# A change to a kernel

A Trainium2 kernel in Tile. Each change is traced through the code before it is run; then its result is given, and at the end why.

## The inputs

The reference program's inputs, by name, type and shape:

~~~text
L0_attn_x: float32 [8, 512, 128]
L0_attn_W_attn: float32 [128, 384]
L0_attn_W_proj: float32 [128, 128]
L0_ffn_router_w: float32 [128, 8]
L0_ffn_w1: float32 [8, 128, 512]
L0_ffn_w2: float32 [8, 512, 128]
L0_c: float32 [8, 128]
L0_wmod: float32 [128, 768]
L1_attn_w_in: float32 [128, 384]
L1_attn_w_gate: float32 [128, 256]
L1_attn_b_gate: float32 [256]
L1_attn_amplitudes: float32 [16, 21]
L1_attn_sharpness: float32 [16, 21]
L1_attn_offsets: float32 [16, 21]
L1_ffn_g1: float32 [128]
L1_ffn_Wq: float32 [128, 128]
L1_ffn_Wdkv: float32 [128, 64]
L1_ffn_Wuk: float32 [64, 128]
L1_ffn_Wuv: float32 [64, 128]
L1_ffn_Wo: float32 [128, 128]
L1_ffn_g2: float32 [128]
L1_ffn_gate_w: float32 [128, 8]
L1_ffn_w1: float32 [8, 128, 256]
L1_ffn_w2: float32 [8, 256, 128]
L1_c: float32 [8, 128]
L1_wmod: float32 [128, 768]
~~~

## The kernel

This version passes the check below. Parts that the changes do not touch are left out, as marked.

~~~python
# ... lines 1 to 4 stand in the diff
from concourse import mybir
from concourse.masks import make_identity
from concourse._compat import with_exitstack
F32 = mybir.dt.float32
F32R = mybir.dt.float32r
BF16 = mybir.dt.bfloat16
I32 = mybir.dt.int32
U32 = mybir.dt.uint32
AF = mybir.ActivationFunctionType
ALU = mybir.AluOpType
AX = mybir.AxisListType
PSUM = bass.MemoryType.PSUM
DRAM = bass.MemoryType.DRAM
B, T, D = 8, 512, 128
P = 128
NB = T // P
HS = 8
NH = 16
NL = 64
NIT = 6
NE0, F0 = 8, 512
NE1, F1 = 8, 256
CAP = B * T // NE0
LAT = 64
NK = 21
class Ring:
    def __init__(self, items):
        self.items, self.n = items, 0
    def next(self):
# ... lines 34 to 41 stand in the diff
    def setup(self, first=0):
        nc, tc, ctx = self.nc, self.tc, self.ctx
        self.cp = cp = ctx.enter_context(tc.tile_pool(name="cp", bufs=1))
        self.dr = dr = ctx.enter_context(tc.tile_pool(name="dr", bufs=1, space=DRAM))
        self.ident = cp.tile([P, P], F32, name="ident")
        make_identity(nc, self.ident)
        self.mhalf = cp.tile([P, NB], F32, name="mhalf")
        nc.gpsimd.memset(self.mhalf, -0.5)
        self.cmask = cp.tile([P, 4], F32, name="cmask")
        nc.vector.tensor_reduce(
            self.cmask,
            self.ident.rearrange("p (r c) -> p c r", c=4),
            AX.X,
            ALU.add,
        )
        self.heads = cp.tile([NH, P], F32, name="heads")
        nc.vector.tensor_reduce(
            self.heads.rearrange("h (g d) -> h g d", d=HS),
            self.ident[:NH, :NH].unsqueeze(2).unsqueeze(3).to_broadcast([NH, NH, HS, 1]),
            AX.X,
            ALU.add,
        )
        self.first = first
        self.xd = [self.A["L0_attn_x"]] + [dr.tile([B, T, D], F32, name=f"x{n}d") for n in range(1, 4)] + [self.out]
    def load_x(self, pool, n, b, tag, bufs=1):
        t = pool.tile([P, NB, D], F32, tag=tag, name=f"{tag}{n}_{b}", bufs=bufs)
# ... lines 68 to 71 left out
    def pmul(self, out, in_, scalar):
        self.nc.gpsimd.tensor_scalar(out, in_, scalar, 0.0, ALU.mult, ALU.add)
    def modulation(self):
        nc, tc, cp = self.nc, self.tc, self.cp
        self.modd = [self.dr.tile([B, 6, D], F32, name=f"modd{l}") for l in range(2)]
        self.modT = cp.tile([P, 2, 2, B], F32, name="modT")
        with tc.tile_pool(name="mods", bufs=1) as sp, tc.tile_pool(name="modp", bufs=2, space=PSUM) as pp:
            for l in range(2):
                crow = sp.tile([B, D], F32, name=f"crow{l}")
# ... lines 81 to 83 left out
                e = sp.tile([B, D], F32, name=f"ce{l}")
                nc.scalar.activation(out=e, in_=crow, func=AF.Exp, scale=-1.0)
                nc.vector.tensor_scalar(e, e, 1.0, None, ALU.add)
                nc.vector.reciprocal(e, e)
                nc.vector.tensor_tensor(e, e, crow, ALU.mult)
                ps = pp.tile([P, 512], F32, tag="m", name=f"mp{l}")
                nc.tensor.transpose(ps[:, :B], e, self.ident[:B, :B])
                scT = sp.tile([P, B], F32, name=f"scT{l}")
                nc.vector.tensor_copy(scT, ps[:, :B])
                row = sp.tile([B, 6, D], F32, name=f"row{l}")
                for h in range(2):
                    pr = pp.tile([P, 512], F32, tag="m", name=f"mr{l}{h}")
                    nc.tensor.matmul(pr[:B, :384], lhsT=scT, rhs=wm[:, 384 * h : 384 * h + 384], start=True, stop=True)
                    nc.vector.tensor_copy(row[:, 3 * h : 3 * h + 3, :], pr[:B, :384].rearrange("p (a b) -> p a b", a=3))
                for j in (1, 4):
                    nc.vector.tensor_scalar(row[:, j, :], row[:, j, :], 1.0, None, ALU.add)
                sg = sp.tile([B, D], F32, name=f"sg{l}")
                ab = sp.tile([B, D], F32, name=f"ab{l}")
# ... lines 102 to 107 left out
                for j in range(2):
                    pt = pp.tile([P, 512], F32, tag="m", name=f"mt{l}{j}")
                    nc.tensor.transpose(pt[:, :B], row[:, j, :], self.ident[:B, :B])
                    nc.vector.tensor_copy(self.modT[:, l, j, :], pt[:, :B])
    def load_mod_bc(self, pool, l, b, j, n=1, bufs=2):
        t = pool.tile([P, n, D], F32, tag=f"mbc{j}", name=f"mbc{l}_{b}_{j}", bufs=bufs)
        self.nc.sync.dma_start(out=t, in_=self.modd[l][b : b + 1, j : j + n, :].to_broadcast([P, n, D]))
        return t
    def norm_stats(self, pool, src, eps, rms, key):
        nc = self.nc
        st = pool.tile([P, NB, 6], F32, tag="st", name=f"st{key}")
        mv = pool.tile([P, NB, 2], F32, tag="mv", name=f"mv{key}")
        for i in range(NB):
            nc.vector.bn_stats(st[:, i, :], src[:, i, :])
            nc.vector.bn_aggr(mv[:, i, :], st[:, i, :])
        r = pool.tile([P, 2, NB], F32, tag="rs", name=f"rs{key}")
        ve = pool.tile([P, NB], F32, tag="ve", name=f"ve{key}")
        if rms:
            nc.gpsimd.tensor_tensor(ve, mv[:, :, 0], mv[:, :, 0], ALU.mult)
            nc.gpsimd.tensor_tensor(ve, ve, mv[:, :, 1], ALU.add)
            nc.gpsimd.tensor_scalar(ve, ve, eps, None, ALU.add)
        else:
            nc.gpsimd.tensor_scalar(ve, mv[:, :, 1], eps, None, ALU.add)
# ... lines 131 to 135 left out
    def normalize(self, pool, src, eps, rms, key, tag="xn", bufs=1):
# ... lines 137 to 139 left out
        for i in range(NB):
            if rms:
                self.pmul(xn[:, i, :], src[:, i, :], r[:, 0, i : i + 1])
            else:
                nc.gpsimd.tensor_scalar(
                    xn[:, i, :], src[:, i, :], r[:, 0, i : i + 1], r[:, 1, i : i + 1], ALU.mult, ALU.add
                )
        return xn
    def transposed(self, pool, bank, xn, scale, bias, key, tag="hT"):
# ... lines 149 to 153 left out
        nc.scalar.activation(out=hT, in_=pt, func=AF.Identity, scale=scale, bias=bias)
        return hT
    def split(self, pool, src, key, tag, scale=1.0, n=T, bufs=1):
# ... lines 157 to 159 left out
        nc.scalar.activation(out=hi, in_=src, func=AF.Copy, scale=scale)
        nc.vector.scalar_tensor_tensor(lo, src, scale, hi.bitcast(F32), ALU.mult, ALU.subtract)
# ... lines 162 to 168 left out
    def l0_attn(self):
        nc, tc = self.nc, self.tc
        with ExitStack() as ctx:
            wp = ctx.enter_context(tc.tile_pool(name="a_w", bufs=1))
            wk = ctx.enter_context(tc.tile_pool(name="a_k", bufs=2))
            w1 = ctx.enter_context(tc.tile_pool(name="a_1", bufs=1))
            psum = ctx.enter_context(tc.tile_pool(name="a_p", bufs=2, space=PSUM))
            dr = ctx.enter_context(tc.tile_pool(name="a_d", bufs=2, space=DRAM))
# ... lines 177 to 197 left out
            def zeros(shape, dt, name, rows=None):
                t = wp.tile(shape, dt, name=name)
# ... lines 200 to 203 left out
            def ring(n, shape, dt, name):
                return Ring([zeros(shape, dt, f"{name}{i}") for i in range(n)])
            q4r = ring(3, [P, 4, T], F32R, "q4")
# ... lines 207 to 212 left out
            for r in k4r.items:
                for s in range(4):
                    nc.sync.dma_start(
                        out=r[96:104, s, :].bitcast(F32).rearrange("p (a l) -> p a l", l=NL),
                        in_=neg[96:104].unsqueeze(1).to_broadcast([8, T // NL, NL]),
# ... lines 218 to 238 left out
            S = [dict() for _ in range(B)]
            def prep(b):
                d = S[b]
# ... lines 242 to 246 left out
                d["q4"], d["k4"] = q4r.next(), k4r.next()
                nc.sync.dma_start(
                    out=d["q4"][96:104].bitcast(F32).rearrange("p s (a x) -> p (s a) x", x=P),
                    in_=zrow.unsqueeze(1).to_broadcast([8, 16, P]),
                )
                for t, (big, nm) in enumerate((("q4", "q"), ("k4", "k"))):
# ... lines 253 to 259 left out
                nc.vector.tensor_reduce(hl, hT.rearrange("p (l w) -> p l w", w=8), AX.X, ALU.add)
                for t, nm in enumerate(("q", "k")):
# ... lines 262 to 266 left out
                    l4 = (ql4r if t == 0 else kl4r).next()
                    f = d[nm + "f"] = wk.tile([P, 4, NL], F32, tag=nm + "f", name=f"{nm}f{b}", bufs=1)
                    nc.scalar.activation(
                        out=f[0:96], in_=pl[0:96, :256].rearrange("p (s l) -> p s l", s=4), func=AF.Copy, scale=0.125
# ... lines 271 to 281 left out
                d["vn"] = vnr.next()
                nc.scalar.copy(d["vn"][:, :, :, 0:16], pv.rearrange("p (j n d) -> p j n d", j=NB, n=8))
                d["klz"] = wk.tile([P, 4, 4, NL], F32R, tag="klz", bufs=3, name=f"klz{b}")
                d["qlz"] = wk.tile([P, 4, 4, NL], F32R, tag="qlz", name=f"qlz{b}", bufs=1)
                d["qlm"] = qlmr.next()
# ... lines 287 to 294 left out
            def mid(b):
                d = S[b]
                M = wk.tile([P, NB, 4, 4], F32, tag="M", name=f"M{b}")
                for i in range(NB):
                    for h in range(2):
                        ps = psF(f"lm{b}{i}{h}")
                        for s in range(2):
                            nc.tensor.matmul(
                                ps[:, 256 * s : 256 * s + 256],
                                lhsT=d["q4"][:, 2 * h + s, i * P : i * P + P],
# ... lines 305 to 308 left out
                        nc.vector.tensor_reduce(
                            M[:, i, 2 * h : 2 * h + 2, :],
                            ps.rearrange("p (s c l) -> p s c l", s=2, c=4),
# ... lines 312 to 316 left out
                for i in range(NB):
                    nc.vector.tensor_copy(ML[:, i, :, 0, :], M[:, i])
                    nc.vector.tensor_tensor(ML[:, i, :, 1, :], M[:, i], ML[:, i, :, 0, :].bitcast(F32), ALU.subtract)
# ... lines 320 to 325 left out
                nc.scalar.copy(MT, pt[0:32, :])
                for s in range(4):
                    nc.sync.dma_start(
                        out=d["q4"][96:104, s, :].bitcast(F32), in_=MT[8 * s : 8 * s + 8, :].bitcast(F32)
# ... lines 330 to 332 left out
                for n in range(8):
                    s, pp = n // 2, n % 2
                    ps = psF(f"nm{b}{n}")
# ... lines 336 to 374 left out
                for n in range(8):
                    nc.scalar.activation(
# ... lines 377 to 379 left out
                        bias=kx[:, 0, n : n + 1],
                        accum_out=kx[:, 1, n : n + 1],
# ... lines 382 to 418 left out
            def second(b):
                d = S[b]
                pn = psB(f"nv{b}")
                for h in range(2):
                    NT = w1.tile([P, NB, 512], F32, tag="NT", name=f"NT{b}{h}")
                    for j in range(NB):
                        ps = psB(f"n{b}{j}{h}")
# ... lines 426 to 464 left out
            def lmap(b):
                d = S[b]
                d["LT"] = []
                for h in range(2):
                    LT = wk.tile([P, 4, T], F32, tag="LT", name=f"LT{b}{h}")
                    for q in range(4):
                        s, pp = 2 * h + q // 2, q % 2
                        ps = psL(f"l{b}{h}{q}")
# ... lines 473 to 489 left out
            def iterate(b, its):
                d = S[b]
                for it in its:
                    last = it == NIT - 1
                    for h in range(2):
# ... lines 495 to 517 left out
                        if not last:
                            nc.scalar.copy(bx[0:64, :, 0:64], Sn[0:64, :, :NL])
                            nc.scalar.copy(bx[64:128, :, 64:128], Sn[64:128, :, :NL])
                        if it == 2:
# ... lines 522 to 525 left out
                            for a in range(2):
                                r, cc = slice(64 * a, 64 * a + 64), slice(64 * a, 64 * a + 64)
                                nc.vector.tensor_tensor(Sn[r, :, :NL], p4[r, :, cc], Sn[r, :, :NL], ALU.add)
                                self.pmul(Sn[r, :, :NL], Sn[r, :, :NL], 0.5)
                                nc.scalar.copy(bx[r, :, cc], Sn[r, :, :NL])
                        d["S"][h] = Sn
                        yield
            def inverse1(b):
                d = S[b]
                yield from self.beside(iterate(b, range(3, NIT)), lmap(b))
                z = zst.next()
                zv = z.rearrange("p n (a d o) -> p n a d o", a=2, o=2)
                for h in range(2):
                    pz = psi(f"p{b}{h}", 1)
                    for n in range(4):
                        nc.tensor.matmul(
                            pz[:, n, 0:8], lhsT=d["bdk"][:, 4 * h + n, :], rhs=d["S"][h][:, n, NL:72], start=True, stop=True
                        )
                    for a in range(2):
                        r = slice(64 * a, 64 * a + 64)
                        nc.vector.tensor_tensor(
                            zv[r, 4 * h : 4 * h + 4, a, :, 0],
                            pz[r, :, 0:8],
                            d["rd"][r, 4 * h : 4 * h + 4].unsqueeze(2).to_broadcast([64, 4, 8]),
# ... lines 550 to 553 left out
            def finish(b):
                d = S[b]
                mb = self.load_mod_bc(wk, 0, b, 2)
                xr = self.load_x(wk, 0, b, "xr")
                num = wk.tile([P, T], F32, tag="num", name=f"num{b}", bufs=1)
                den = dr.tile([NH, T], F32, tag="den", name=f"den{b}")
                for h in range(2):
                    py = psL(f"y{b}{h}")
                    for q in range(4):
                        nc.tensor.matmul(
                            py[32 * q : 32 * q + 32, :],
                            lhsT=d["z"][:, 4 * h + q, :],
                            rhs=d["LT"][h][:, q, :],
                            start=True,
                            stop=True,
                        )
                    ys = wk.tile([P, T], F32, tag="ys", name=f"ys{b}{h}")
                    nc.scalar.copy(ys, py)
                    nc.sync.dma_start(out=num[64 * h : 64 * h + 64, :], in_=ys[0:128:2, :])
                    nc.sync.dma_start(out=den[8 * h : 8 * h + 8, :], in_=ys[1:128:16, :])
                    yield
                yield from self.divide(wk, dr, psL, num, den, b)
                yT = num
                yield
                wg = wk.tile([P, D], F32, tag="wg", name=f"wg{b}")
                nc.vector.tensor_tensor(wg, wpj, mb[:, 0, :], ALU.mult)
                po = psL(f"o{b}")
                for i in range(NB):
                    nc.tensor.matmul(po[:, i * P : i * P + P], lhsT=yT[:, i * P : i * P + P], rhs=wg, start=True, stop=True)
                nc.vector.tensor_tensor(xr, xr, po.rearrange("p (i d) -> p i d", i=NB), ALU.add)
                self.store_x(xr, 1, b)
                yield
            def front(b):
                yield from prep(b)
                yield from mid(b)
            def back(b):
                yield from second(b)
                yield from inverse0(b)
            def last(b):
                yield from inverse1(b)
                yield from finish(b)
            self.pipeline([front, back, last])
    @staticmethod
    def beside(*gens):
        gens = list(gens)
        while gens:
            for g in list(gens):
                try:
                    next(g)
# ... lines 603 to 605 left out
    def l0_ffn(self):
        nc, tc = self.nc, self.tc
        with ExitStack() as ctx:
            wp = ctx.enter_context(tc.tile_pool(name="b_w", bufs=1))
            wk = ctx.enter_context(tc.tile_pool(name="b_k", bufs=2))
            psum = ctx.enter_context(tc.tile_pool(name="b_p", bufs=2, space=PSUM))
            dr = ctx.enter_context(tc.tile_pool(name="b_d", bufs=1, space=DRAM))
# ... lines 613 to 642 left out
            carry = wp.tile([P, B + 1, NE0], F32, name="carry")
            nc.vector.memset(carry[:, 0, :], 0.0)
            slotg = wp.tile([P, B, NB], I32, name="slotg")
            gk = wp.tile([P, B, NB], F32, name="gk")
            def bc8(ap):
                return ap.unsqueeze(2).to_broadcast([P, NB, NE0])
            def route(b):
# ... lines 650 to 652 left out
                bd = lambda j: mb[:, j : j + 1, :].to_broadcast([P, NB, D])
                nc.vector.tensor_tensor(h, xn, bd(1), ALU.mult)
                nc.vector.tensor_tensor(h, h, bd(0), ALU.add)
# ... lines 656 to 667 left out
                nc.scalar.activation(out=q[:, 1], in_=q[:, 0], func=AF.Exp)
                nc.vector.tensor_reduce(t[:, 1, :], q[:, 1], AX.X, ALU.add)
# ... lines 670 to 685 left out
                nc.vector.tensor_tensor(carry[:, b + 1, :], tot, carry[:, b, :], ALU.add)
                nc.vector.tensor_tensor(
                    q[:, 0], pos, carry[:, b : b + 1, :].to_broadcast([P, NB, NE0]), ALU.add
                )
                nc.vector.tensor_tensor(q[:, 0], q[:, 0], oh, ALU.mult)
                nc.vector.tensor_reduce(t[:, 0, :], q[:, 0], AX.X, ALU.add)
                nc.vector.tensor_scalar(t[:, 3, :], t[:, 0, :], float(CAP), None, ALU.is_lt)
                nc.vector.tensor_tensor(gk[:, b, :], t[:, 1, :], t[:, 3, :], ALU.mult)
                nc.vector.tensor_scalar(t[:, 2, :], t[:, 2, :], -float(CAP), float(NE0 * CAP), ALU.mult, ALU.add)
                g = wk.tile([P, 2, NB], F32, tag="rg", name=f"rg{b}")
                nc.vector.scalar_tensor_tensor(g[:, 0, :], t[:, 0, :], float(CAP - 1), t[:, 2, :], ALU.min, ALU.add)
                nc.vector.tensor_copy(slotg[:, b, :], g[:, 0, :])
                nc.vector.tensor_scalar(t[:, 3, :], t[:, 3, :], -float(2 * SL), float(2 * SL), ALU.mult, ALU.add)
                nc.vector.tensor_tensor(g[:, 1, :], g[:, 0, :], t[:, 3, :], ALU.add)
                slots = wk.tile([P, NB], I32, tag="slots", name=f"slots{b}")
                nc.vector.tensor_copy(slots, g[:, 1, :])
                for i in range(NB):
                    nc.gpsimd.indirect_dma_start(
                        out=ebuf,
                        out_offset=bass.IndirectOffsetOnAxis(ap=slots[:, i : i + 1], axis=0),
# ... lines 706 to 711 left out
            for b in range(B):
                for _ in route(b):
                    pass
# ... lines 715 to 736 left out
            for b in range(B):
# ... lines 738 to 750 left out
                nc.vector.tensor_tensor(xr, xr, y, ALU.add)
                self.store_x(xr, 2, b)
    def l1_attn(self):
        nc, tc = self.nc, self.tc
        with ExitStack() as ctx:
            wp = ctx.enter_context(tc.tile_pool(name="c_w", bufs=1))
            wk = ctx.enter_context(tc.tile_pool(name="c_k", bufs=2))
            dr = ctx.enter_context(tc.tile_pool(name="c_d", bufs=2, space=DRAM))
# ... lines 759 to 773 left out
            bias = self.tisa_bias(wp)
            psum = ctx.enter_context(tc.tile_pool(name="c_p", bufs=2, space=PSUM))
            bank = lambda tag, bufs: lambda key: psum.tile([P, 512], F32, tag=tag, name=f"{tag}{key}", bufs=bufs)
            psP, psS, psZ, psA = bank("p", 1), bank("s", 3), bank("z", 3), bank("a", 1)
            st = self.stacks(wp, dr, 4, 4)
            v4r = self.value_ring(wp, 3)
            S = [dict() for _ in range(B)]
            def norm(b):
                S[b]["xn"] = self.normalize(wk, self.load_x(wk, 2, b, "xi"), 1e-5, False, f"c{b}", bufs=2)
                yield
            def prep(b):
                d = S[b]
                xn = d.pop("xn")
                sc, bi = self.modT[:, 1, 1, b : b + 1], self.modT[:, 1, 0, b : b + 1]
                hT = self.transposed(wk, psP, xn, sc, bi, f"c{b}")
                yield
                pr = psP(f"r{b}")
                for i in range(NB):
                    j = NB - 1 - i
                    nc.tensor.matmul(pr[:, j * P : j * P + P], lhsT=xn[:, i, :], rhs=flip, start=True, stop=True)
                hR = wk.tile([P, T], F32, tag="hR", name=f"hR{b}", bufs=1)
                nc.scalar.activation(out=hR, in_=pr, func=AF.Identity, scale=sc, bias=bi)
                yield
                for t, (nm, h) in enumerate((("q", hT), ("k", hR))):
                    pq = psP(f"{nm}{b}")
                    nc.tensor.matmul(pq, lhsT=wqk[t], rhs=h, start=True, stop=True)
                    hi, lo = self.split(wk, pq, f"c{b}", nm, scale=isq if t == 0 else 1.0)
                    d[nm] = self.put_parts(st, nm, (hi, lo, hi) if t == 0 else (hi, hi, lo))
                    yield
                pv = psP(f"v{b}")
                for j in range(NB):
                    nc.tensor.matmul(
                        pv[:, j * P : j * P + P], lhsT=hR[:, j * P : j * P + P], rhs=wnat[:, D : 2 * D], start=True, stop=True
                    )
                d["v4"] = v4r.next()
                nc.scalar.copy(
                    d["v4"].rearrange("p j h (d o) -> p j h d o", o=4)[:, :, :, :, 0],
# ... lines 811 to 878 stand in the diff
                mb = self.load_mod_bc(wk, 1, b, 2)
                oT = d["num"]
                yield from self.divide(wk, dr, psP, oT, d["den"], f"c{b}")
                yield
                hga = wk.tile([P, D], F32, tag="hga", name=f"hga{b}")
                nc.vector.tensor_scalar(hga, mb[:, 0, :], 0.5, None, ALU.mult)
                for h in range(2):
                    pg = psP(f"g{b}{h}")
                    p3 = pg.rearrange("p (i x) -> p i x", i=2)
                    for i in range(2):
                        nc.tensor.matmul(p3[:, i, :], lhsT=one1, rhs=bgate, start=True, stop=False)
                        nc.tensor.matmul(
                            p3[:, i, :], lhsT=oT[:, (2 * h + i) * P : (2 * h + i) * P + P], rhs=wgate, start=False, stop=True
                        )
                    tg = wk.tile([P, 2, D], F32, tag="tg", name=f"tg{b}{h}")
                    nc.scalar.activation(out=tg, in_=p3[:, :, D:], func=AF.Tanh, scale=0.5)
                    nc.vector.scalar_tensor_tensor(tg, tg, 1.0, p3[:, :, :D], ALU.add, ALU.mult)
                    nc.gpsimd.tensor_tensor(tg, tg, hga.unsqueeze(1).to_broadcast([P, 2, D]), ALU.mult)
                    nc.gpsimd.tensor_tensor(xr[:, 2 * h : 2 * h + 2, :], xr[:, 2 * h : 2 * h + 2, :], tg, ALU.add)
# ... lines 898 to 904 stand in the diff
            self.moe_in = [dict() for _ in range(B)]
            dm = ctx.enter_context(self.tc.tile_pool(name="m_d", bufs=1, space=DRAM))
            self.mla(mp, dm)
            self.moe(mp)
    def mla(self, mp, dm):
        nc, tc = self.nc, self.tc
        with ExitStack() as ctx:
            wp = ctx.enter_context(tc.tile_pool(name="d_w", bufs=1))
            wk = ctx.enter_context(tc.tile_pool(name="d_k", bufs=2))
            dr = ctx.enter_context(tc.tile_pool(name="d_d", bufs=2, space=DRAM))
            psum = ctx.enter_context(tc.tile_pool(name="d_p", bufs=2, space=PSUM))
            bank = lambda tag, bufs: lambda key: psum.tile([P, 512], F32, tag=tag, name=f"{tag}{key}", bufs=bufs)
            psP, psS, psZ, psA = bank("p", 1), bank("s", 3), bank("z", 3), bank("a", 1)
            isq = 1.0 / math.sqrt(HS)
            A = self.A
            def load(name, shape, src, eng=nc.sync, pool=wp):
                t = pool.tile(shape, F32, name=name)
                eng.dma_start(out=t, in_=src)
                return t
# ... lines 924 to 942 left out
            st = self.stacks(wp, dr, 4, 4)
            v4r = self.value_ring(wp, 3)
            S = self.moe_in
            def norm(b):
                d = S[b]
                mb = d["mb"] = self.load_mod_bc(wk, 1, b, 3, 3, 5)
                bd = lambda j: mb[:, j : j + 1, :].to_broadcast([P, NB, D])
                xn = self.normalize(wk, self.load_x(wk, 3, b, "xi", 1), 1e-5, False, f"d{b}")
                h = d["h"] = wk.tile([P, NB, D], F32, tag="h", name=f"hd{b}", bufs=5)
                nc.gpsimd.tensor_tensor(h, xn, bd(1), ALU.mult)
                nc.gpsimd.tensor_tensor(h, h, bd(0), ALU.add)
                yield
                d["hn"] = self.normalize(wk, h, 1e-6, True, f"d1{b}", "hn", 2)
                yield
            def prep(b):
                d = S[b]
                hn = d.pop("hn")
                hT = self.transposed(wk, psP, hn, g1, 0.0, f"d{b}")
                yield
                pq = psP(f"q{b}")
                nc.tensor.matmul(pq, lhsT=wq, rhs=hT, start=True, stop=True)
                hi, lo = self.split(wk, pq, f"d{b}", "q", scale=isq)
                d["q"] = self.put_parts(st, "q", (hi, lo, hi))
                yield
                pc = psP(f"c{b}")
                nc.tensor.matmul(pc[:LAT], lhsT=wdkv, rhs=hT, start=True, stop=True)
                cT = wk.tile([LAT, T], F32, tag="cT", name=f"cT{b}")
                nc.scalar.copy(cT, pc[:LAT])
                yield
                pk = psP(f"k{b}")
                nc.tensor.matmul(pk, lhsT=wuk, rhs=cT, start=True, stop=True)
                hi, lo = self.split(wk, pk, f"d{b}", "k")
                d["k"] = self.put_parts(st, "k", (hi, hi, lo))
                yield
                pv = psP(f"v{b}")
                for j in range(NB):
                    nc.tensor.matmul(
                        pv[:, j * P : j * P + P], lhsT=cT[:, j * P : j * P + P], rhs=wuv, start=True, stop=True
                    )
                d["v4"] = v4r.next()
                nc.scalar.copy(
                    d["v4"].rearrange("p j h (d o) -> p j h d o", o=4)[:, :, :, :, 0],
                    pv.rearrange("p (j h d) -> p j h d", j=NB, h=NH),
                )
                yield
            def stack(b, s):
                S[b][s] = self.stack(st, S[b]["q"], S[b]["k"], s)
            def scores(b, s):
                q4, kz = S[b][s]
                M = wk.tile([P, NB, 4], F32, tag="M", name=f"Md{b}{s}")
                for i in range(NB):
                    n = P * (i + 1)
                    g = T // n
                    for c0 in range(0, 4, g):
                        ps = psS(f"{b}{s}{i}{c0}")
                        nc.tensor.matmul(
                            ps[:, : g * n].rearrange("p (c x) -> p c x", c=g),
                            lhsT=q4[:, i * P : i * P + P],
                            rhs=kz[:, c0 : c0 + g, :n],
                            start=True,
                            stop=True,
                        )
                        for c in range(g):
                            junk = wk.tile([P, T], BF16, tag="junk", name=f"jd{b}{s}{i}{c0}{c}", bufs=6)
                            nc.vector.tensor_tensor_reduce(
                                out=junk[:, :n],
                                in0=ps[:, c * n : c * n + n],
                                in1=maskq[:, T - n :],
                                scale=1.0,
                                scalar=-3.0e38,
                                op0=ALU.add,
                                op1=ALU.max,
                                accum_out=M[:, i, c0 + c : c0 + c + 1],
                            )
                        yield
                self.maxima(wk, psP, M, q4, f"d{b}{s}")
                yield
            def weights(b, s):
                d = S[b]
                q4, kz = d.pop(s)
                if s == 0:
                    d["num"] = wk.tile([P, T], F32, tag="num", name=f"numd{b}")
                    d["den"] = dr.tile([NH, T], F32, tag="den", name=f"dend{b}")
                pa = psA(f"{b}{s}")
                Es = []
                for j in range(NB + 2):
                    if j < NB:
                        E = wk.tile([P, 4, T], F32, tag="E", name=f"Ed{b}{s}{j}", bufs=4)
                        Es.append(E)
# ... lines 1032 to 1034 left out
                        for c0 in range(0, 4, g):
                            ps = psZ(f"{b}{s}{j}{c0}")[:, : g * (T - w)].rearrange("p (c x) -> p c x", c=g)
                            for c in range(g):
                                nc.tensor.matmul(
                                    ps[:, c, :], lhsT=kz[:, c0 + c, lo : lo + P], rhs=q4[:, w:], start=True, stop=True
                                )
                            nc.scalar.activation(out=E[:, c0 : c0 + g, lo:], in_=ps[:, :, lo - w :], func=AF.Exp)
                            if c0 == 0 and g == 1:
                                yield
                        nc.gpsimd.affine_select(
                            out=E[:, :, lo : lo + P], in_=E[:, :, lo : lo + P], pattern=[[0, 4], [1, P]],
# ... lines 1046 to 1048 left out
                    if j >= 2:
                        lo = (j - 2) * P
                        for c in range(4):
                            nc.tensor.matmul(
                                pa[32 * c : 32 * c + 32, lo:],
                                lhsT=d["v4"][:, j - 2, 4 * s + c, :],
                                rhs=Es[j - 2][:, c, lo:],
# ... lines 1056 to 1059 left out
                self.gather_heads(wk, pa, d["num"], d["den"], s, f"d{b}{s}")
                yield
            def finish(b):
                d = S[b]
                h, mb, xr = d.pop("h"), d.pop("mb"), self.load_x(wk, 3, b, "xr", 1)
                oT = d["num"]
                yield from self.divide(wk, dr, psP, oT, d["den"], f"d{b}")
                yield
                po = psP(f"w{b}")
                for i in range(NB):
                    nc.tensor.matmul(po[:, i * P : i * P + P], lhsT=oT[:, i * P : i * P + P], rhs=wo, start=True, stop=True)
                nc.vector.tensor_tensor(h, h, po.rearrange("p (i d) -> p i d", i=NB), ALU.add)
                yield
                hn = self.normalize(wk, h, 1e-6, True, f"d2{b}")
                nc.gpsimd.tensor_tensor(h, h, mb[:, 2:3, :].to_broadcast([P, NB, D]), ALU.mult)
                nc.gpsimd.tensor_tensor(xr, xr, h, ALU.add)
# ... lines 1076 to 1079 left out
                pt = psP(f"m{b}")
# ... lines 1081 to 1083 left out
                nc.scalar.activation(out=mT, in_=pt, func=AF.Copy, scale=g2)
# ... lines 1085 to 1087 left out
                pl = psP(f"l{b}")
# ... lines 1089 to 1094 left out
                bc8 = lambda ap: ap.unsqueeze(2).to_broadcast([P, NB, NE1])
                nc.vector.tensor_copy(q[:, 0], pl[:, : NB * NE1].rearrange("p (i e) -> p i e", i=NB))
                for k in range(2):
# ... lines 1098 to 1102 left out
                    if k == 0:
                        nc.vector.scalar_tensor_tensor(q[:, 0], q[:, 1], -1.0e38, q[:, 0], ALU.mult, ALU.add)
                nc.vector.tensor_tensor(t[:, 1, :], t[:, 1, :], t[:, 0, :], ALU.subtract)
                nc.scalar.activation(out=t[:, 1, :], in_=t[:, 1, :], func=AF.Exp)
                nc.vector.tensor_scalar(t[:, 0, :], t[:, 1, :], 1.0, None, ALU.add)
# ... lines 1108 to 1112 left out
                nc.vector.tensor_tensor(comb, q[:, 1], q[:, 2], ALU.add)
                yield
            self.attention_pipeline(norm, prep, stack, scores, weights, finish)
    def moe(self, mp):
        nc, tc = self.nc, self.tc
        with ExitStack() as ctx:
            wp = ctx.enter_context(tc.tile_pool(name="e_w", bufs=1))
# ... lines 1120 to 1124 left out
            nc.scalar.copy(w1[0], self.mw1)
            nc.vector.tensor_tensor(w1[1], self.mw1, w1[0].bitcast(F32), ALU.subtract)
            for b in range(B):
# ... lines 1128 to 1134 left out
                for e in range(NE1):
# ... lines 1136 to 1153 left out
                    for i in range(NB):
# ... lines 1155 to 1157 left out
                        else:
                            nc.vector.scalar_tensor_tensor(acc[:, i, :], pi, cb, acc[:, i, :], ALU.mult, ALU.add)
                nc.gpsimd.tensor_tensor(acc, acc, d["gb"].unsqueeze(1).to_broadcast([P, NB, D]), ALU.mult)
                nc.gpsimd.tensor_tensor(acc, acc, base, ALU.add)
                self.store_x(acc, 4, b)
    def attention_pipeline(self, norm, prep, stack, scores, weights, finish):
        def middle(b):
            for s in range(4):
                g = [scores(b, s)]
                n = 4 * b + s
                if n >= 2:
                    g.append(weights((n - 2) // 4, (n - 2) % 4))
                for k, _ in enumerate(self.beside(*g)):
                    if k == 6 and n + 1 < 4 * B:
                        stack((n + 1) // 4, (n + 1) % 4)
                    yield
        def ends(b):
            if b + 1 < B:
                yield from prep(b + 1)
            if b + 2 < B:
                yield from norm(b + 2)
            if b >= 2:
                yield from finish(b - 2)
        for b in range(2):
            for _ in norm(b):
                pass
        for _ in prep(0):
            pass
        stack(0, 0)
        for b in range(B):
            self.paced(middle(b), ends(b))
        for s in (2, 3):
            for _ in weights(B - 1, s):
                pass
        for b in (B - 2, B - 1):
            for _ in finish(b):
                pass
    def paced(self, main, side):
        n = 0
        done = False
        for _ in main:
# ... lines 1199 to 1204 left out
        for _ in side:
            pass
    def tisa_bias(self, wp):
        nc, tc = self.nc, self.tc
        bias = wp.tile([P, NH, 7 * P], F32, name="tbias")
# ... lines 1210 to 1244 left out
    def stacks(self, wp, dr, nq, nk):
        nc = self.nc
        q = [wp.tile([P, T], F32R, name=f"sq{i}") for i in range(nq)]
        kz = [wp.tile([P, 4, T], F32R, name=f"skz{i}") for i in range(nk)]
# ... lines 1249 to 1265 left out
    def stack(self, st, qd, kd, s):
        nc = self.nc
        q4, kz = st["q"].next(), st["kz"].next()
        nc.sync.dma_start(out=q4.bitcast(F32), in_=qd[4 * s : 4 * s + 4].rearrange("h l d t -> (h l d) t"))
        for c in range(4):
            nc.sync.dma_start(
                out=kz[32 * c : 32 * c + 24, c, :].bitcast(F32), in_=kd[4 * s + c].rearrange("l d t -> (l d) t")
            )
        return q4, kz
    def maxima(self, wk, bank, M, q4, key):
        nc = self.nc
        ML = wk.tile([P, NB, 2, 4], F32R, tag="ML", name=f"ML{key}")
        nc.vector.tensor_copy(ML[:, :, 0, :], M)
        nc.vector.tensor_tensor(ML[:, :, 1, :], M, ML[:, :, 0, :].bitcast(F32), ALU.subtract)
        pt = bank(f"m{key}")
        for i in range(NB):
            nc.tensor.transpose(pt[0:8, i * P : i * P + P], ML[:, i].rearrange("p h c -> p (h c)").bitcast(F32), self.ident)
        MT = wk.tile([8, T], F32R, tag="MT", name=f"MT{key}")
        nc.scalar.copy(MT, pt[0:8, :])
        for l in range(2):
            nc.scalar.dma_start(out=q4[24 + l : P : 32].bitcast(F32), in_=MT[4 * l : 4 * l + 4].bitcast(F32))
# ... lines 1287 to 1295 left out
    def gather_heads(self, wk, pa, num, den, s, key):
        nc = self.nc
        av = wk.tile([P, T], F32, tag="av", name=f"av{key}", bufs=1)
        nc.scalar.copy(av, pa)
        nc.scalar.dma_start(out=num[32 * s : 32 * s + 32, :], in_=av[0:P:4, :])
        nc.scalar.dma_start(out=den[4 * s : 4 * s + 4, :], in_=av[1:P:32, :])
# ... lines 1302 to 1373 left out
~~~

## The check

Each version is built for the chip and then run in the instruction-level simulator with its race detector on. The run must end, and the outputs must be finite and agree with the reference within bounds. A version can fail by a data race, a semaphore race, a deadlock, NaN or inf, wrong values, a read of memory that it has not written, or a refusal by the build. The simulator fills memory that was never written with NaN and refuses most reads of bytes that still belong to an earlier tile. Tile gives a tile its slot at its first write; tiles of one tag take their slots in the order in which the code first writes them, while other ready work may be reordered; a deadlock over slots is found when the kernel is built.

## Change 1, to the kernel above

~~~diff
--- before.py
+++ after.py
@@ -1,4 +1,6 @@
 import math
+from collections import defaultdict
+from itertools import chain
 from contextlib import ExitStack
 import concourse.bass as bass
 import concourse.tile as tile
@@ -34,8 +36,14 @@
         t = self.items[self.n % len(self.items)]
         self.n += 1
         return t
-def bc(ap, shape):
-    return ap.to_broadcast(shape)
+class Slots:
+    def __init__(self):
+        self.due = defaultdict(list)
+    def at(self, slot, fn):
+        self.due[slot].append(fn)
+    def run(self, slot):
+        for fn in self.due.pop(slot, ()):
+            fn()
 class K:
     def __init__(self, ctx, tc, A, out):
         self.ctx, self.tc, self.nc, self.A, self.out = ctx, tc, tc.nc, A, out
@@ -811,68 +819,83 @@
                     pv.rearrange("p (j h d) -> p j h d", j=NB, h=NH),
                 )
                 yield
-            def stack(b, s):
-                S[b][s] = self.stack(st, S[b]["q"], S[b]["k"], s)
-            def scores(b, s):
-                q4, kz = S[b][s]
-                M = wk.tile([P, NB, 4], F32, tag="M", name=f"Mc{b}{s}")
-                for i in range(NB):
-                    for c in range(4):
-                        ps = psS(f"{b}{s}{i}{c}")
-                        nc.tensor.matmul(
-                            ps, lhsT=q4[:, i * P : i * P + P], rhs=kz[:, c, :], start=True, stop=True
-                        )
-                        sb = wk.tile([P, T], BF16, tag="sb", name=f"sb{b}{s}{i}{c}", bufs=4)
-                        nc.vector.tensor_tensor_reduce(
-                            out=sb,
-                            in0=ps,
-                            in1=bias[:, 4 * s + c, i * P : i * P + T],
-                            scale=1.0,
-                            scalar=-3.0e38,
-                            op0=ALU.add,
-                            op1=ALU.max,
-                            accum_out=M[:, i, c : c + 1],
-                        )
-                        if c % 2:
-                            yield
-                self.maxima(wk, psP, M, q4, f"c{b}{s}")
-                yield
-            def weights(b, s):
-                d = S[b]
-                q4, kz = d.pop(s)
+            slots = Slots()
+            NT = 16
+            N = 4 * B
+            def score(n, t):
+                b, s = divmod(n, 4)
+                i, c = divmod(t, 4)
+                d = S[b]
+                if t == 0:
+                    d["M", s] = wk.tile([P, NB, 4], F32, tag="M", name=f"Mc{n}")
+                q4, kz = d[s]
+                ps = psS(f"{n}_{t}")
+                nc.tensor.matmul(ps, lhsT=q4[:, i * P : i * P + P], rhs=kz[:, c, :], start=True, stop=True)
+                def consume():
+                    junk = wk.tile([P, T], BF16, tag="sb", name=f"sb{n}_{t}", bufs=4)
+                    nc.vector.tensor_tensor_reduce(
+                        out=junk,
+                        in0=ps,
+                        in1=bias[:, 4 * s + c, i * P : i * P + T],
+                        scale=1.0,
+                        scalar=-3.0e38,
+                        op0=ALU.add,
+                        op1=ALU.max,
+                        accum_out=d["M", s][:, i, c : c + 1],
+                    )
+                slots.at(NT * n + t + 1, consume)
+            def weight(n, t):
+                b, s = divmod(n, 4)
+                j, c = divmod(t, 4)
+                d = S[b]
+                q4, kz = d[s]
+                g = NT * (n + 2) + t
+                if c == 0:
+                    d["E", s, j] = wk.tile([P, 4, T], F32, tag="E", name=f"E{n}_{j}", bufs=4)
+                E = d["E", s, j]
+                ps = psZ(f"{n}_{t}")
+                nc.tensor.matmul(ps, lhsT=kz[:, c, j * P : j * P + P], rhs=q4, start=True, stop=True)
+                bj = bias[:, 4 * s + c, j * P : j * P + T]
+                if t in POOLED:
+                    slots.at(g + 1, lambda: nc.scalar.copy(E[:, c, :], ps))
+                    slots.at(g + 2, lambda: nc.gpsimd.tensor_tensor(E[:, c, :], E[:, c, :], bj, ALU.add))
+                else:
+                    slots.at(g + 1, lambda: nc.vector.tensor_tensor(E[:, c, :], ps, bj, ALU.add))
+                if c % 2:
+                    e = E[:, c - 1 : c + 1, :]
+                    slots.at(g + 3, lambda: nc.scalar.activation(out=e, in_=e, func=AF.Exp))
+                if c == 3:
+                    slots.at(g + 5, lambda: average(n, j))
+            def average(n, j):
+                b, s = divmod(n, 4)
+                d = S[b]
+                if j == 0:
+                    d["pa"] = psA(f"{n}")
+                E = d.pop(("E", s, j))
+                pa = d["pa"]
+                for c in range(4):
+                    nc.tensor.matmul(
+                        pa[32 * c : 32 * c + 32, :],
+                        lhsT=d["v4"][:, j, 4 * s + c, :],
+                        rhs=E[:, c, :],
+                        start=(j == 0),
+                        stop=(j == NB - 1),
+                    )
+            def gather(n):
+                b, s = divmod(n, 4)
+                d = S[b]
                 if s == 0:
                     d["num"] = wk.tile([P, T], F32, tag="num", name=f"numc{b}")
                     d["den"] = dr.tile([NH, T], F32, tag="den", name=f"denc{b}")
-                pa = psA(f"{b}{s}")
-                Es = []
-                for j in range(NB + 1):
-                    if j < NB:
-                        E = wk.tile([P, 4, T], F32, tag="E", name=f"E{b}{s}{j}", bufs=4)
-                        Es.append(E)
-                        for c in range(4):
-                            ps = psZ(f"{b}{s}{j}{c}")
-                            nc.tensor.matmul(ps, lhsT=kz[:, c, j * P : j * P + P], rhs=q4, start=True, stop=True)
-                            bj = bias[:, 4 * s + c, j * P : j * P + T]
-                            if c < 3:
-                                nc.scalar.copy(E[:, c, :], ps)
-                                nc.gpsimd.tensor_tensor(E[:, c, :], E[:, c, :], bj, ALU.add)
-                            else:
-                                nc.vector.tensor_tensor(E[:, c, :], ps, bj, ALU.add)
-                            if c % 2:
-                                nc.scalar.activation(out=E[:, c - 1 : c + 1, :], in_=E[:, c - 1 : c + 1, :], func=AF.Exp)
-                                yield
-                    if j:
-                        for c in range(4):
-                            nc.tensor.matmul(
-                                pa[32 * c : 32 * c + 32, :],
-                                lhsT=d["v4"][:, j - 1, 4 * s + c, :],
-                                rhs=Es[j - 1][:, c, :],
-                                start=(j == 1),
-                                stop=(j == NB),
-                            )
-                        yield
-                self.gather_heads(wk, pa, d["num"], d["den"], s, f"c{b}{s}")
-                yield
+                self.gather_heads(wk, d["pa"], d["num"], d["den"], s, f"c{n}")
+            def stack(n):
+                b, s = divmod(n, 4)
+                S[b][s] = self.stack(st, S[b]["q"], S[b]["k"], s)
+            def top(n):
+                b, s = divmod(n, 4)
+                self.maxima(wk, psP, S[b].pop(("M", s)), S[b][s][0], f"c{n}")
+            SIDE = 3
+            POOLED = {1, 3, 5, 6, 7, 9, 11, 13, 14, 15}
             def finish(b):
                 d = S[b]
                 xr = self.load_x(wk, 2, b, "xr", 1)
@@ -898,7 +921,39 @@
                     yield
                 self.store_x(xr, 3, b)
                 yield
-            self.attention_pipeline(norm, prep, stack, scores, weights, finish)
+            def ends(b):
+                if b + 1 < B:
+                    yield from prep(b + 1)
+                if b + 2 < B:
+                    yield from norm(b + 2)
+                if b >= 1:
+                    yield from finish(b - 1)
+            for b in range(2):
+                for _ in norm(b):
+                    pass
+            for _ in prep(0):
+                pass
+            stack(0)
+            side = iter(())
+            for g in range(NT * (N + 3)):
+                n, t = divmod(g, NT)
+                if t == 12 and n % 4 == 0 and n // 4 < B + 1:
+                    side = chain(side, ends(n // 4))
+                if t == 6 and n + 1 < N:
+                    stack(n + 1)
+                if t == 2 and 1 <= n <= N:
+                    top(n - 1)
+                if t == 7 and n >= 3:
+                    gather(n - 3)
+                if n < N:
+                    score(n, t)
+                if 2 <= n < N + 2:
+                    weight(n - 2, t)
+                slots.run(g)
+                if g % SIDE == 0:
+                    next(side, None)
+            for _ in side:
+                pass
     def l1_ffn(self):
         with ExitStack() as ctx:
             mp = ctx.enter_context(self.tc.tile_pool(name="m_w", bufs=1))
~~~

### Trace

1. The diff, hunk by hunk.
   - Imports: `defaultdict` and `chain` are added.
   - `bc` is removed and `Slots`, a dictionary of deferred emissions, is added.
   - In `l1_attn`, `stack/scores/weights` become `score`, `weight`, `average`, `gather`, `stack`, `top`. They touch tags `M`, `sb` (4), `E` (4), `num`, DRAM tag `den`, and PSUM tags `s` (3), `z` (3), `a` (1), `p` (1).
   - `attention_pipeline` is replaced by a loop over `g`, with `ends(b)` calling `finish(b - 1)`, one side step every `SIDE = 3` slots.

2. Removed name. The printed lines call `bc8`, `load_mod_bc` and `.to_broadcast`, never `bc(`. Uses in left-out lines cannot be judged. The new imports serve `Slots` and the loop.

3. Closures. Does a deferred lambda see a later `c`, `ps` or `E`? Each is a local of one call of `score` or `weight`, so each lambda keeps its own. `run` comes after `score` and `weight` in the same slot, and every delay is at least 1, so no entry falls into a slot already run. The last `average` is due at 16*33+15+5 = 548, below the loop end of 560.

4. Scores.
   - `score(0,0)` writes a bank at g=0 and it is consumed at g=1. `score(0,15)` is consumed at g=16, and `top(0)` runs at g=18, so all sixteen columns of `M` precede `maxima`.
   - `M` has two slots: M(n) is first written at 16n+1, and M(n-2) was last read at 16(n-1)+2. Tag `s` holds at most two tiles of three. This closes.

5. Ring of q and kz, four items. `stack(n+1)` at 16n+6 reuses the item of n-3, whose last `weight` matmul was emitted at 16(n-1)+15 = 16n-1. `weight(n)` begins at 16(n+2), after `top(n)` at 16(n+1)+2 rewrote the q4 rows. This closes.

6. Weights and E.
   - For t=0 (not pooled) VectorE writes E at g+1. For t=1 (pooled) ScalarE copies at g+1 and GpSimd adds at g+2, and Exp over columns 0 and 1 comes at g+3. So both adds are emitted before Exp.
   - Column pair 2,3 gets its Exp at offset 4j+6, and `average` runs at 4j+8. E(j) is first written at 4j+1, so at most two or three of the four slots are live.
   - The GpSimd operands are E and `bias`, both SBUF, while PSUM is read by ScalarE and VectorE only. The Trainium skill's PSUM page forbids GpSimd any PSUM operand, and none is given.

7. Bank `a`, one slot. `average(n,0)` first writes at 16(n+2)+8 and `average(n,3)` ends at 16(n+2)+20 = 16(n+3)+4. `gather(n)` reads at 16(n+3)+7, and `average(n+1,0)` writes at 16(n+3)+8. The four groups per bank sit on partitions 32c to 32c+31. The Trainium skill's PSUM page makes the written bits per bank and quadrant, so their `start` flags do not clear one another. This closes.

8. Does prep arrive before its stack? `ends(0)` joins at g=12, and steps fall at 12, 15, 18, 21, 24 (five yields of `prep(1)`) and 27 (`norm(2)`). `stack(4)` runs at n=3, t=6, g=54. Both q and k were emitted by g=21. This closes.

9. Does finish come after the last gather of its batch? `finish(b)` uses `oT = d["num"]` and `d["den"]`. The writers are in `gather_heads`: `num[32 * s : 32 * s + 32, :]` and `den[4 * s : 4 * s + 4, :]`, one quarter per s.
   - Batch 0: gather(0) at n=3, t=7, g=55; gather(1) at 71; gather(2) at 87; gather(3) at 6*16+7 = 103.
   - `ends(1)` joins at n=4, t=12, g=76. `ends(0)` was exhausted by g=30, because `finish` needs b >= 1. Steps: 78, 81, 84, 87, 90 give the five yields of `prep(2)`; 93 gives `norm(3)`; 96 enters `finish(0)`.
   - So `finish(0)` starts at 96 and steps again at 99 and 102, all before gather(3) at 103. Even `average(3,3)`, which completes `pa` for s=3, is due only at 5*16+15+5 = 100.

10. Could the unseen body of `divide` delay its reads past the gather? Its lines are left out, so batch 0 alone leaves three steps of doubt. The last batches remove most of it.
   - `ends(7)` has neither prep nor norm. It joins at 64*7+12 = 460, so `finish(6)` starts at 462 if the side is empty. gather(27) comes at n=30, t=7, g=487. That leaves nine steps: 462, 465, ..., 486.
   - `ends(8)` joins at 32*16+12 = 524 and `finish(7)` starts at 525. gather(31) comes at 34*16+7 = 551. Nine steps again, 525 to 549.
   - After `divide`, `finish` prints one yield, one per `h`, and one after `store_x`. Only a `divide` yielding about nine times before it touches its operands, or a backlog of that size, would escape.
   - A backlog: there are 21 or 22 steps per batch, against 5 + 1 + 4 plus the yields of `divide`, so none builds up unless `divide` yields about a dozen times.

11. Does Tile order the early read after the later gather? Tile derives dependencies from the accesses in the order the code emits them, so a read emitted first can only be a read before a write. The semaphores would make gather(3) wait for the divide, not the reverse.
   - Rows 12..15 of `den` have therefore no writer under this tile name when `divide` reads them.
   - For batch 0 the tiles are the first in their slots, and for later batches the slots last held another batch's tile. The tiles of batch 0 were opened at g=55, so `d["num"]` exists and no Python key error hides this.

12. Remaining: `num` has two slots. `num(b)` opens at 64b+55, after `finish(b-2)` was emitted, so no slot cycle shows there.

13. Weighing. The slot pipeline for scores, weights, E, `pa` and the rings closes by count. The side chain does not: `finish(b-1)` is entered seven slots before the last quarter of `num` and `den` is emitted for batch 0, and some 25 slots before it for the last two batches. The forecast is a read of bytes not yet written for that tile. NaN flowing on through the reciprocal is the next likeliest name for the same fault.

Verdict before the run: it reads memory that it has not written, or goes out of bounds (chance of passing: 6 in 100).

### Result

The version produced NaN or inf.

~~~text
NonfiniteError: denc0_7944 has 2048 nan elements, 25%
~~~

## Trying a fix

Step 9 found this. `denc0_7944` is batch 0's `den`, 16 rows of 512; its 2048 NaN elements, 25%, are the four rows `gather(3)` supplies. The finish must join after that gather, at slot 64b+39, while staying one batch behind and leaving prep early.

~~~diff
--- before.py
+++ after.py
@@ -927,6 +927,4 @@
                 if b + 2 < B:
                     yield from norm(b + 2)
-                if b >= 1:
-                    yield from finish(b - 1)
             for b in range(2):
                 for _ in norm(b):
@@ -938,6 +936,8 @@
             for g in range(NT * (N + 3)):
                 n, t = divmod(g, NT)
-                if t == 12 and n % 4 == 0 and n // 4 < B + 1:
+                if t == 12 and n % 4 == 0 and n // 4 < B:
                     side = chain(side, ends(n // 4))
+                if t == 8 and n % 4 == 2 and n >= 4:
+                    side = chain(side, finish(n // 4 - 1))
                 if t == 6 and n + 1 < N:
                     stack(n + 1)
~~~

Each finish joins one slot after its fourth gather: 104 against 103 for batch 0, 552 against 551 for batch 7, inside the 560 slots. `num` and `den` are then fully written. The slot of `num` is wanted again at 64b+119, well after a finish begun near 64b+42 unless `divide` yields very often. The remaining risk is a slot cycle in unseen `divide`, or an ordering fault the NaN hid; the counted parts close. Chance of passing: 85 in 100.

The patched version passed the check.

The run confirms that every finish now reads full `num` and `den`; the patched version was not run on a chip. It cures the fault and keeps the one-batch lag, the slots and the early prep. `finish(0)` is entered at 105 instead of 96 and `finish(7)` at 552 instead of 525. In "after that gather, at slot 64b+39", b is the batch after the finished one: `gather(3)` is at 103.

## Why change 1 failed

For conflicting accesses to one tile Tile keeps the order in which the code emits them. A read emitted before a write can therefore only be ordered ahead of it, and the step of a side generator that emits the read has to come after the last gather that the read depends on.

The old kernel was protected by calling `finish(b - 2)` in `ends(b)`: `weights(b - 2, 3)` had been emitted in `middle(b - 1)`.

A chip (not run) would be harmed too: the divide would take stale bytes in those rows.

The trace in hindsight. The forecast was right that the version fails and why, but the verdict named a read of unwritten memory, while the check reported NaN or inf. Step 9 decided it, and its 96, 102 and 103 recount. Step 13 put the unwritten read first and named NaN as the next likeliest report of it.

Step 11 is false where it says "for later batches the slots last held another batch's tile": `num` sits in a pool with `bufs=2`, so batch 1 also opens a fresh slot of it and the reuse begins with batch 2.

Steps 10 and 12 rested on the left-out body of `divide`. The result settles the doubt in step 10 for batch 0: the read was emitted after `gather(2)` at 87 and before `gather(3)`, because exactly one quarter is NaN.

To carry over. When a pipeline is rebuilt as deferred slots with a separately paced side generator, compute the slot of the last write to each buffer the side reads and the first step at which the side can reach it, for the first and the last batch, where the preceding side work differs.
